# A change to a kernel

A Trainium2 kernel in Tile for eight cores. Each change is traced through the code before it is run; then its result is given, and at the end why.

## The inputs

From the reference program:

~~~python
kernel_name = 'mk_seq_preln_d1_jaxref_r8_77fbf1'
_drawn_inputs = setup_float32
def setup_float32(seed: int=0):
    np.random.seed(seed)
    _w = jnp.asarray
    def _L0_attn_setup():
        import jax, jax.numpy as jnp
        import numpy as np
        N_HEADS = 16
        key = jax.random.key(0)
        ks = jax.random.split(key, 9)
        B, S, D = (2, 256, 256)
        s = 0.02
        return {'X': jax.random.normal(ks[0], (B, S, D), jnp.float32), 'Wq': jax.random.normal(ks[1], (D, D), jnp.float32) * s, 'bq': jax.random.normal(ks[2], (D,), jnp.float32) * s, 'Wk': jax.random.normal(ks[3], (D, D), jnp.float32) * s, 'bk': jax.random.normal(ks[4], (D,), jnp.float32) * s, 'Wv': jax.random.normal(ks[5], (D, D), jnp.float32) * s, 'bv': jax.random.normal(ks[6], (D,), jnp.float32) * s, 'Wo': jax.random.normal(ks[7], (D, D), jnp.float32) * s, 'bo': jax.random.normal(ks[8], (D,), jnp.float32) * s}
    _L0_attn_in = _L0_attn_setup()
    def _L0_ffn_setup():
        import jax, jax.numpy as jnp
        import numpy as np
        K_TOP = 2
        key = jax.random.key(0)
        k0, k1, k2 = jax.random.split(key, 3)
        B, S, D, E, F = (4, 256, 256, 8, 256)
        x = jax.random.normal(k0, (B, S, D), dtype=jnp.float32)
        Wr = jax.random.normal(k1, (D, E), dtype=jnp.float32) * 0.02
        We = jax.random.normal(k2, (E, D, F), dtype=jnp.float32) * 0.02
        be = jnp.zeros((E, F), dtype=jnp.float32)
        return {'x': x, 'Wr': Wr, 'We': We, 'be': be}
    _L0_ffn_in = _L0_ffn_setup()
    _d = {'L0_attn_X': _L0_attn_in['X'], 'L0_attn_Wq': _L0_attn_in['Wq'], 'L0_attn_bq': _L0_attn_in['bq'], 'L0_attn_Wk': _L0_attn_in['Wk'], 'L0_attn_bk': _L0_attn_in['bk'], 'L0_attn_Wv': _L0_attn_in['Wv'], 'L0_attn_bv': _L0_attn_in['bv'], 'L0_attn_Wo': _L0_attn_in['Wo'], 'L0_attn_bo': _L0_attn_in['bo'], 'L0_ffn_Wr': _L0_ffn_in['Wr'], 'L0_ffn_We': _L0_ffn_in['We'], 'L0_ffn_be': _L0_ffn_in['be']}
    _x0 = _d['L0_attn_X']
    _d['L0_attn_X'] = jax.random.normal(jax.random.fold_in(jax.random.key(0), 1), (1, 2048, 256), dtype=_x0.dtype)
    del _x0
    return _d
def setup_float32(seed=0):
    import zlib
    import numpy as np
    out = dict(_drawn_inputs(seed))
    spreads = {'L0_ffn_be': (0.0, 0.1)}
    factors = {'L0_attn_Wq': 8.0,
     'L0_attn_bq': 8.0,
     'L0_attn_Wk': 8.0,
     'L0_attn_bk': 8.0,
     'L0_attn_Wv': 4.347,
     'L0_attn_bv': 2.722}
    for name, (base, spread) in spreads.items():
        noise = np.random.default_rng([zlib.crc32(name.encode()), seed]).standard_normal(out[name].shape)
        drawn = base * np.exp(spread * noise) if base else spread * noise
        out[name] = jnp.asarray(drawn.astype(out[name].dtype))
    for name, factor in factors.items():
        out[name] = (out[name] * factor).astype(out[name].dtype)
    return out
def setup_inputs():
    return {k: jnp.asarray(v).astype(jnp.bfloat16) for k, v in setup_float32(0).items()}
~~~

## The kernel

This version passes the check below. Parts that the changes do not touch are left out, as marked.

~~~python
import math
from concourse import bass, mybir
from concourse.libnrt import CoreAddress, get_dma_mask_from_physical, logical_to_physical_core_id
F32 = mybir.dt.float32
BF16 = mybir.dt.bfloat16
F16 = mybir.dt.float16
I32 = mybir.dt.int32
ACT = mybir.ActivationFunctionType
ALU = mybir.AluOpType
S, D, H, DH, E = 2048, 256, 16, 16, 8
P = 128
EPS = 1e-5
NEG = -1.0e9
SHIFT = 45.0
DEN_LO, DEN_HI = 1.2e-32, 1.0e33
SAFE = P
def input_shard_spec():
    return {}
def kernel(tc, ins, outs):
    nc = tc.nc
    X = ins["L0_attn_X"][0]
    out = outs[0]
    Wq, Wk, Wv, Wo = (ins["L0_attn_W" + n][:] for n in "qkvo")
    bq, bv, bo = (ins["L0_attn_b" + n][:] for n in "qvo")
    Wr, We, be = (ins["L0_ffn_" + n][:] for n in ("Wr", "We", "be"))
# ... lines 26 to 34 left out
def body(tc, nc, X, out, attn_w, attn_b, ffn, cp, wp, scp, oap, wkp):
    Wq, Wk, Wv, Wo = attn_w
    bq, bv, bo = attn_b
    Wr, We, be = ffn
    V, A, G, T, SP = nc.vector, nc.scalar, nc.gpsimd, nc.tensor, nc.sync
    A.preload_act_table_set("natural_log_exp_and_others")
    xq = [cp.tile([P, D], BF16, name=f"xq{t}") for t in range(2)]
    xk = [cp.tile([P, 4, D], BF16, name="xk0")]
    xs = {n: cp.tile([P, D], BF16, name="xs" + n) for n in ("near", "far")}
    w_sb = {n: cp.tile([P, 2, D], BF16, name=f"w{n}") for n in "qkvo"}
    bqc = cp.tile([P, 2], BF16, name="bqc")
    bvb = cp.tile([P, D], BF16, name="bvb")
    boT = cp.tile([P, 2], BF16, name="boT")
    bo_z = cp.tile([P, D], BF16, name="bo_z")
    wr_sb = cp.tile([P, 2, E], BF16, name="wr_sb")
    we_sb = cp.tile([P, 2, E, D], BF16, name="we_sb")
    be_sb = cp.tile([2 * E, D], BF16, name="be_sb")
    sel = cp.tile([2 * E, E, P], F16, name="sel")
# ... lines 53 to 55 left out
    def wsrc(w):
        return w.rearrange("(a p) d -> p a d", p=P)
    A.dma_start(out=w_sb["q"][:], in_=wsrc(Wq))
    A.dma_start(out=xk[0][:, 0, :], in_=Xk[0][:, 0, :])
    A.dma_start(out=w_sb["k"][:], in_=wsrc(Wk))
# ... lines 61 to 75 left out
    warm = cp.tile([P, 512], BF16, name="warm")
    G.memset(warm[:], 0.0)
    identf = cp.tile([P, P], F16, name="identf")
    identb = cp.tile([P, P], BF16, name="identb")
    for t in (identb, identf):
        G.memset(t[:], 0.0)
        G.affine_select(out=t[:], in_=t[:], compare_op=ALU.not_equal, fill=1.0, base=0,
                        pattern=[[-1, P]], channel_multiplier=1)
    epst = cp.tile([P, 1], F32, name="epst")
    mhalf = cp.tile([P, 1], F32, name="mhalf")
    half = cp.tile([P, 1], F32, name="half")
    for tile, value in ((epst, EPS), (mhalf, -0.5), (half, 0.5)):
        G.memset(tile[:], value)
    hsel = cp.tile([P, 4, 1], F32, name="hsel")
# ... lines 90 to 92 left out
        G.affine_select(out=hsel[sl], in_=hsel[sl], compare_op=ALU.is_ge, fill=0.0, base=0,
                        pattern=[[-16, 4], [0, 1]], channel_multiplier=1)
        G.affine_select(out=hsel[sl], in_=hsel[sl], compare_op=ALU.is_ge, fill=0.0, base=15,
                        pattern=[[16, 4], [0, 1]], channel_multiplier=-1)
    bqf = cp.tile([P, 2], F32, name="bqf")
    W0 = P + 8
    mt = cp.tile([P, W0], F32, name="mt")
    kind = cp.tile([P, P], BF16, name="kind")
    qind = cp.tile([P, 4, 16], BF16, name="qind")
# ... lines 102 to 105 left out
        G.affine_select(out=mt[sl], in_=mt[sl], compare_op=ALU.is_ge, fill=NEG, base=7,
                        pattern=[[-1, W0]], channel_multiplier=8)
        G.affine_select(out=qind[sl], in_=qind[sl], compare_op=ALU.not_equal, fill=1.0, base=0,
                        pattern=[[0, 4], [-1, 16]], channel_multiplier=1)
    gpid = G.partition_id()
    G.tensor_copy(out=kind[:], in_=mt[:, bass.ds(7 - gpid, P)])
    G.tensor_copy(out=bqf[:], in_=bqc[:])
    vp = [cp.tile([P, 4, H, 32], BF16, name="vp0")]
    kT_own = {n: cp.tile([P, 2, P], F16, name="kT_own_" + n) for n in xs}
    vp_own = {n: cp.tile([P, H, 32], BF16, name="vp_own_" + n) for n in xs}
    kT_all = {n: cp.tile([P, 8, 2 * P], F16, name="kT_all_" + n) for n in xs}
    vp_all = {n: cp.tile([P, 8, H * 32], BF16, name="vp_all_" + n) for n in xs}
# ... lines 118 to 121 left out
    mine = [cp.tile([P, D], BF16, name=f"mine{t}") for t in range(2)]
    every = [cp.tile([P, 7, D], BF16, name=f"every{t}") for t in range(2)]
    V.memset(vp[0][:, :, :, 16:32], 1.0)
    row0 = cp.tile([P, P], BF16, name="row0")
    ones = cp.tile([P, 1], F16, name="ones")
    G.memset(ones[:], 1.0)
    ok = [cp.tile([P, 4, 4, 1], F16, name=f"ok{t}") for t in range(2)]
    flag = [cp.tile([1, 1], I32, name=f"flag{t}") for t in range(2)]
    wT = {n: cp.tile([P, 2, D], BF16, name=f"wT{n}") for n in "qkvo"}
    def transpose_w(n, eng, early=False):
        if early:
            ps = scp.tile([P, 2, 2, D], BF16, name="sc")[:, 0]
        else:
            ps = wkp.tile([P, 2, D], BF16, name="wk")[:]
        for a in range(2):
            for b in range(2):
                T.transpose(ps[:, b, a * P:(a + 1) * P], w_sb[n][:, a, b * P:(b + 1) * P], identb[:])
        evac(eng, wT[n][:], ps)
    def evac(eng, dst, src):
        if eng is A:
            A.copy(out=dst, in_=src)
        else:
            V.tensor_copy(out=dst, in_=src)
    def stats(*pairs):
        sts = [wp.tile([P, 6], F32, name="st1", bufs=8) for _ in pairs]
        for st, (_, src) in zip(sts, pairs):
            V.bn_stats(out=st[:], in_=src)
        for st, (dst, _) in zip(sts, pairs):
            V.bn_aggr(out=dst, in_=st[:])
    class Norm:
        def __init__(self, n, name):
            self.mv = cp.tile([P, n, 2], F32, name="mv" + name)
            self.r = cp.tile([P, n], F32, name="r" + name)
            self.nm = cp.tile([P, n], F32, name="n" + name)
        def rstd_part(self, lo, hi):
            r = self.r[:, lo:hi]
            G.tensor_scalar(out=r, in0=self.mv[:, lo:hi, 1], scalar1=EPS, scalar2=None, op0=ALU.add)
            G.tensor_tensor(out=r, in0=r, in1=mhalf[:].to_broadcast([P, hi - lo]), op=ALU.pow)
        def nmr(self):
            G.tensor_tensor(out=self.nm[:], in0=self.mv[:, :, 0], in1=self.r[:], op=ALU.mult)
            G.tensor_scalar(out=self.nm[:], in0=self.nm[:], scalar1=-1.0, scalar2=None, op0=ALU.mult)
        def rstd(self, eng=G):
            if eng is G:
                self.rstd_part(0, self.mv.shape[1])
            else:
                A.activation(self.r[:], self.mv[:, :, 1], ACT.Ln, bias=epst[:, 0:1])
                A.activation(self.r[:], self.r[:], ACT.Exp, scale=-0.5)
        def apply(self, eng, i, dst, src):
            if eng is G:
                G.tensor_scalar(out=dst, in0=src, scalar1=self.r[:, i:i + 1], scalar2=self.nm[:, i:i + 1],
                                op0=ALU.mult, op1=ALU.add)
            else:
                eng.tensor_scalar(out=dst, in0=src, scalar1=self.mv[:, i, 0:1], scalar2=self.r[:, i:i + 1],
                                  op0=ALU.subtract, op1=ALU.mult)
    n_first = Norm(2, "f")
    n_k1 = Norm(1, "k01")
# ... lines 178 to 180 left out
    xqh = [cp.tile([P, D], F16, name=f"xqh{t}") for t in range(2)]
    xqT = [cp.tile([P, 2, P], F16, name=f"xqT{t}") for t in range(2)]
    qz = [[cp.tile([P, 4, P], F16, name=f"qz{t}{ch}") for ch in range(2)] for t in range(2)]
    def q_T(t):
        ps = wkp.tile([P, 2, P], F16, name="wk")
        for b in range(2):
            T.transpose(ps[:, b, :], xqh[t][:, b * P:(b + 1) * P], identf[:])
        V.tensor_copy(out=xqT[t][:], in_=ps[:])
    def q_proj(t):
        ps = wkp.tile([P, 2, 1, P], F32, name="wk")
        for ch in range(2):
            for b in range(2):
                T.matmul(ps[:, ch, 0, :], lhsT=wT["q"][:, b, ch * P:(ch + 1) * P], rhs=xqT[t][:, b, :],
                         start=(b == 0), stop=(b == 1))
        return ps
    def q_pad(t, ch, ps):
        V.scalar_tensor_tensor(
            out=qz[t][ch][:], in0=ps[:, ch].to_broadcast([P, 4, P]), scalar=bqf[:, ch:ch + 1],
            in1=hsel[:].to_broadcast([P, 4, P]), op0=ALU.add, op1=ALU.mult)
    xh = [[cp.tile([P, D], F16, name=f"xh{j}") for j in range(4 * q, 4 * q + 4)] for q in range(1)]
    xT = [cp.tile([P, 2, 4 * P], F16, name=f"xT{q}") for q in range(1)]
    kT = [cp.tile([P, 2, 4 * P], F16, name=f"kT{q}") for q in range(1)]
    def key_T(q, lo, hi, eng=V):
        n = hi - lo
        ps = wkp.tile([P, 2, n * P], F16, name="wk")
        for i in range(n):
            for b in range(2):
                T.transpose(ps[:, b, i * P:(i + 1) * P], xh[q][lo + i][:, b * P:(b + 1) * P], identf[:])
        evac(eng, xT[q][:, :, lo * P:hi * P], ps[:])
    def key_k(q, ch, lo=0, hi=4, eng=V):
        chs = [ch] if ch is not None else [0, 1]
        n = hi - lo
        ps = wkp.tile([P, len(chs), n * P], F32, name="wk")
        for i, c in enumerate(chs):
            for b in range(2):
                T.matmul(ps[:, i], lhsT=wT["k"][:, b, c * P:(c + 1) * P], rhs=xT[q][:, b, lo * P:hi * P],
                         start=(b == 0), stop=(b == 1))
        evac(eng, kT[q][:, chs[0]:chs[-1] + 1, lo * P:hi * P], ps[:])
    def key_v(q, lo, hi):
        n = hi - lo
        ps = wkp.tile([P, n, H, DH], F32, name="wk")
        for i in range(n):
            for b in range(2):
                T.matmul(ps[:, i], lhsT=xT[q][:, b, (lo + i) * P:(lo + i + 1) * P], rhs=wT["v"][:, b, :],
                         start=(b == 0), stop=(b == 1))
        V.tensor_tensor(
            out=vp[q][:, lo:hi, :, 0:16], in0=ps[:],
            in1=bvb[:].rearrange("p (o h d) -> p o h d", o=1, d=DH).to_broadcast([P, n, H, DH]), op=ALU.add)
    xh_own = {n: cp.tile([P, D], F16, name="xh_own_" + n) for n in xs}
    xT_own = {n: cp.tile([P, 2, P], F16, name="xT_own_" + n) for n in xs}
    def own_stats(n):
        stats((n_own[n].mv[:, 0, :], xs[n][:]))
        n_own[n].rstd()
        G.memset(vp_own[n][:, :, 16:32], 1.0)
    def own_norm(n):
        n_own[n].apply(V, 0, xh_own[n][:], xs[n][:])
    def own_T(n):
        ps = wkp.tile([P, 2, P], F16, name="wk")
        for b in range(2):
            T.transpose(ps[:, b, :], xh_own[n][:, b * P:(b + 1) * P], identf[:])
        V.tensor_copy(out=xT_own[n][:], in_=ps[:])
    def own_k(n):
        ps = wkp.tile([P, 2, P], F32, name="wk")
        for c in range(2):
            for b in range(2):
                T.matmul(ps[:, c], lhsT=wT["k"][:, b, c * P:(c + 1) * P], rhs=xT_own[n][:, b, :],
                         start=(b == 0), stop=(b == 1))
        V.tensor_copy(out=kT_own[n][:], in_=ps[:])
    def own_v(n):
        ps = wkp.tile([P, H, DH], F32, name="wk")
        for b in range(2):
            T.matmul(ps[:], lhsT=xT_own[n][:, b, :], rhs=wT["v"][:, b, :], start=(b == 0), stop=(b == 1))
        V.tensor_tensor(out=vp_own[n][:, :, 0:16], in0=ps[:], in1=bvb[:].rearrange("p (h d) -> p h d", d=DH),
                        op=ALU.add)
    spin_ps = []
    def spin(n, width=512):
        ps = spin_ps[-1]
        for _ in range(n * 512 // width):
            T.matmul(ps[:, 0:width], lhsT=warm[:, 0:P], rhs=warm[:, 0:width], start=True, stop=True,
                     skip_group_check=True)
    def keep_warm(n, tile, start=False):
        for _ in range(n):
            T.matmul(tile[:, 2:4], lhsT=warm[:, 0:P], rhs=warm[:, 0:256].rearrange("p (a b) -> p a b", a=2),
                     start=start, stop=True, skip_group_check=True)
    spin_ps.append(oap.tile([P, 4, P], F32, name="oacc1")[:].rearrange("p a b -> p (a b)"))
    spin(5, 32)
    stats((n_first.mv[:, 1, :], xk[0][:, 0, :]))
    transpose_w("q", A, True)
    stats((n_first.mv[:, 0, :], xq[0][:]))
    n_first.rstd(A)
    transpose_w("k", A, True)
    stats((n_k1.mv[:, 0, :], xk[0][:, 1, :]))
    n_k1.rstd()
# ... lines 274 to 285 left out
    q_pad(0, 0, ps_q)
    key_k(0, None, 0, 1, A)
    q_pad(0, 1, ps_q)
    G.memset(bo_z[:], 0.0)
# ... lines 290 to 293 left out
    cen = cp.tile([P, 2, D], BF16, name="cen")
    ov = out[0].rearrange("(t p c) d -> t p c d", t=2, c=8)
    opened = {}
    colls = {
        "keys": tc.collective(replica_groups=[list(range(8))], sems=2,
                              shared_outs=[d[n][:] for n in xs for d in (kT_all, vp_all)]),
        "rows": tc.collective(replica_groups=[list(range(8))], sems=2, shared_outs=[e[:] for e in every]),
    }
    def open_coll(name):
        opened[name] = colls[name].__enter__()
    def close_coll(name):
        colls[name].__exit__(None, None, None)
    def zero_slots(t):
        G.memset(every[t][:], 0.0)
    increments = {n: 0 for n in xs}
    def share_k(n):
        cc = opened["keys"]
        increments[n] += cc.remote_dma_broadcast_einops(
            kT_all[n][:], kT_own[n][:].rearrange("p c k -> p (c k)"), remote_sem=cc.sems[n == "far"],
            repeat="R p f -> S p R f")
    def share_v(n):
        cc = opened["keys"]
        increments[n] += cc.remote_dma_broadcast_einops(
            vp_all[n][:], vp_own[n][:].rearrange("p h d -> p (h d)"), remote_sem=cc.sems[n == "far"],
            repeat="R p f -> S p R f")
    def receive(n):
        cc = opened["keys"]
        cc.wait_inc(cc.sems[n == "far"], increments[n], acquire=[kT_all[n][:], vp_all[n][:]])
    def centering():
        G.memset(cen[:], -1.0 / D)
        for a in range(2):
            G.affine_select(out=cen[:, a], in_=cen[:, a], compare_op=ALU.not_equal, fill=1.0 - 1.0 / D, base=P * a,
                            pattern=[[-1, D]], channel_multiplier=1)
    def selectors():
        G.memset(sel[:], 0.0)
        G.affine_select(out=sel[:], in_=sel[:], compare_op=ALU.not_equal, fill=1.0, base=-E,
                        pattern=[[-1, E], [0, P]], channel_multiplier=1)
    def send(t):
        cc = opened["rows"]
        for arm in tc.SwitchCoreId([mybir.EngineType.Pool], n=128):
            rank = arm.logical % 8
            base = arm.logical - rank
            dst = logical_to_physical_core_id(base, arm.node_id_4)
            if rank:
                peer = CoreAddress.from_physical(dst)
                cc.remote_dma(
                    every[t][:, rank - 1, :], mine[t][:], remote_sem=cc.sems[t], pid=peer.pnc,
                    routing_id=peer.rid, dma_engine_mask=get_dma_mask_from_physical(arm.pa.phys, dst))
            else:
                cc.wait_entry_barrier(synchronizes=[every[t][:]])
                inc = 0
                for r in range(1, 8):
                    src = logical_to_physical_core_id(base + r, arm.node_id_4)
                    inc += get_dma_mask_from_physical(src, dst).bit_count()
                cc.wait_inc(cc.sems[t], inc, acquire=[every[t][:]])
    oacc = [oap.tile([P, 4, P], F32, name=f"oacc{t}") for t in range(2)]
    def head_of(g, m):
        return (g // 2) * 8 + 2 * m + (g % 2)
    def one(t, j):
        w = P - max(16 * j - P * t, 0)
        return [(t, j, w, (0, 1))] if w <= 64 else [(t, j, w, (0,)), (t, j, w, (1,))]
    def mix(*blocks):
        return [u for b in blocks for u in b]
# ... lines 357 to 360 left out
    def scores(u):
# ... lines 362 to 364 left out
        ps = scp.tile([P, 2, 512], F32, name="sc")
        for ci, ch in enumerate(chs):
            for rt in range(2):
                rows = slice(64 * rt, 64 * rt + 64)
                o = ps[:, rt, ci * 4 * w:(ci + 1) * 4 * w].rearrange("p (a w) -> p a w", w=w)
                if j < 4:
                    keys = kT[0][rows, ch, jj * P:(jj + 1) * P]
                else:
                    keys = kT_of["near"][rows, j - 4, ch, :] if j < 8 else kT_of["far"][rows, j - 8, ch, :]
                T.matmul(o, lhsT=keys, rhs=qz[t][ch][rows, :, P - w:P],
                         start=(ci == 0), stop=not diag, skip_group_check=True)
                if diag:
                    T.matmul(o[:, :, 0:16], lhsT=kind[rows, :], rhs=qind[rows, :, :],
                             start=False, stop=True, skip_group_check=True)
        units_ps[u] = ps
        if u >= 2:
            exps(u)
    units_ps = {}
    def exps(u):
        t, j, w, chs = units[u]
        ps = units_ps.pop(u)
        n = len(chs)
        pt = wp.tile([P, 2, 4 * n * w], BF16, name="pt", bufs=12)
        A.activation(pt[:], ps[:, :, 0:4 * n * w], ACT.Exp, scale=0.25, bias=-SHIFT)
        ptiles[u] = pt
    started = set()
    def pv(u):
        t, j, w, chs = units[u]
        q, jj = divmod(j, 4)
        pt = ptiles.pop(u)
        if j < 4:
            vals = vp[0][:, j]
        else:
            vals = vp_of["near"][:, j - 4] if j < 8 else vp_of["far"][:, j - 8]
        for ci, ch in enumerate(chs):
            for gi in range(2):
                for m in range(4):
                    rt, a = m // 2, 2 * (m % 2) + gi
                    key = (t, m)
                    lo = ci * 4 * w + a * w
                    T.matmul(oacc[t][32 * m:32 * m + 32, 2 * ch + gi, P - w:P],
                             lhsT=vals[:, head_of(2 * ch + gi, m), :], rhs=pt[:, rt, lo:lo + w],
                             start=key not in started, stop=True, skip_group_check=True)
                    started.add(key)
    class Tail:
        def __init__(self, t, tag=""):
            self.t = t
            self.tag = tag
            mk = lambda shape, dt, name: cp.tile(shape, dt, name=f"{name}_{t}{tag}")
            self.tr = {}
            self.oT = mk([P, 2, P], BF16, "oT")
            self.x2 = mk([P, D], F32, "x2")
            self.mv = mk([P, 2], F32, "mv")
            self.rs = mk([P, 1], F32, "rs")
            self.sd = mk([P, 1], F32, "sd")
            self.ve = mk([P, 1], F32, "ve")
            self.x2T = mk([P, 2, P], F16, "x2T")
            self.mx = mk([P, 8], F32, "mx")
            self.sub = mk([P, E + 6], F32, "sub")
            self.top = mk([P, 8], F32, "top")
# ... lines 425 to 429 left out
            self.ng = 2 * E if not t and not tag else E
            self.numS = mk([P, self.ng], F16, "numS")
            self.den = mk([P, 1], F32, "den")
            self.rd = mk([P, 1], F32, "rd")
            self.gT = mk([self.ng, P], F16, "gT")
        def norm(self, b0, b1, tr=None):
            t, n = self.t, b1 - b0
            given = tr is not None
            if not given:
                tr = cp.tile([P, 4, n, 32], F32, name=f"tr{t}{b0}")
            rec = cp.tile([P, 4, n, 1], F32, name=f"rec{t}{b0}{self.tag}")
            on = cp.tile([P, 2, n, 2, 16], BF16, name=f"on{t}{b0}{self.tag}")
            if given:
                pass
            elif n == 4:
                V.transpose(out=tr[:].rearrange("p g b r -> p (g b r)"),
                            in_=oacc[t][:].rearrange("p g q -> p (g q)"))
            else:
                V.transpose(out=tr[:].rearrange("p g b r -> p g (b r)"), in_=oacc[t][:, :, 32 * b0:32 * b1])
            V.reciprocal(out=rec[:], in_=tr[:, :, :, 16:17])
            self.tr[b0] = tr
            for gp in range(2):
                V.tensor_tensor(
                    out=on[:, gp].rearrange("p b g d -> p g b d"), in0=tr[:, 2 * gp:2 * gp + 2, :, 0:16],
                    in1=rec[:, 2 * gp:2 * gp + 2].to_broadcast([P, 2, n, 16]), op=ALU.mult)
            if n == 4:
                V.transpose(out=self.oT[:].rearrange("p g q -> p (g q)"),
                            in_=on[:].rearrange("p h b g d -> p (h b g d)"))
            else:
                V.transpose(out=self.oT[:, :, 32 * b0:32 * b1], in_=on[:].rearrange("p h b g d -> p h (b g d)"))
        def check(self, b0, b1):
            den = self.tr[b0][:, :, :, 16:17]
            dst = ok[self.t][:, :, b0:b1]
            V.scalar_tensor_tensor(out=dst, in0=den, scalar=DEN_HI, in1=den, op0=ALU.min, op1=ALU.is_equal)
            V.scalar_tensor_tensor(out=dst, in0=den, scalar=DEN_LO, in1=dst, op0=ALU.is_ge, op1=ALU.mult)
        def pre_outT(self, pool, name):
            self.psT_t = pool.tile([P, 4, P], F32, name=name)
            self.psT = self.psT_t[:, 0:2]
            for b in range(2):
                sl = slice(b * P, (b + 1) * P)
                T.matmul(self.psT[:, b], lhsT=xqc[self.t][:, sl], rhs=identf[:], start=(b == 0), stop=False,
                         skip_group_check=True)
                for a in range(2):
                    T.matmul(self.psT[:, b], lhsT=cen[:, a, sl], rhs=boT[:, a:a + 1].to_broadcast([P, P]),
                             start=False, stop=False, skip_group_check=True)
        def projT(self):
            for b in range(2):
                for gp in range(2):
                    T.matmul(self.psT[:, b], lhsT=woc[:, gp, b * P:(b + 1) * P], rhs=self.oT[:, gp, :],
                             start=False, stop=(gp == 1), skip_group_check=True)
        def evacT(self, eng=V):
            evac(eng, self.x2T[:], self.psT)
        def pre_out(self, ps):
            self.psa = ps
            T.matmul(self.psa, lhsT=identb[:], rhs=xq[self.t][:], start=True, stop=False)
            T.matmul(self.psa, lhsT=row0[:], rhs=bo_z[:], start=False, stop=False)
        def proj(self):
            for gp in range(2):
                T.matmul(self.psa, lhsT=self.oT[:, gp, :], rhs=wT["o"][:, gp, :], start=False, stop=(gp == 1))
        def stat(self):
            stats((self.mv[:], self.psa))
        def keep(self, eng=V):
            evac(eng, self.x2[:], self.psa)
        def rstd(self, eng=G):
            if eng is A:
                A.activation(self.ve[:], self.mv[:, 1:2], ACT.Ln, bias=epst[:, 0:1])
                A.activation(self.rs[:], self.ve[:], ACT.Exp, scale=-0.5)
                A.activation(self.sd[:], self.ve[:], ACT.Exp, scale=0.5)
                return
            G.tensor_scalar(out=self.ve[:], in0=self.mv[:, 1:2], scalar1=EPS, scalar2=None, op0=ALU.add)
            for out, power in ((self.rs, mhalf), (self.sd, half)):
                G.tensor_tensor(out=out[:], in0=self.ve[:], in1=power[:], op=ALU.pow)
        def logits(self):
            ps = wkp.tile([P, 64], F32, name="wk")
            self.psl = ps[:, 0:E]
            self.psg = ps[0:1, 16:32]
            for b in range(2):
                T.matmul(self.psl, lhsT=self.x2T[:, b, :], rhs=wr_sb[:, b, :],
                         start=(b == 0), stop=(b == 1))
        def count(self):
            T.matmul(self.psg, lhsT=ones[:], rhs=ok[self.t][:].rearrange("p g b o -> p (g b o)"),
                     start=True, stop=True)
        def guard(self):
            V.tensor_reduce(out=flag[self.t][:], in_=self.psg, op=ALU.min, axis=mybir.AxisListType.X)
        def route_a(self):
            V.max(out=self.mx[:], in_=self.psl)
            V.tensor_scalar(out=self.sub[:, 0:E], in0=self.psl, scalar1=self.mx[:, 0:1], scalar2=None,
                            op0=ALU.subtract)
            V.tensor_scalar(out=self.top[:, 0:2], in0=self.mx[:, 0:2], scalar1=self.mx[:, 0:1], scalar2=None,
                            op0=ALU.subtract)
            V.match_replace(out=self.rep[:], in_to_replace=self.top[:], in_values=self.sub[:], imm_value=2.0)
        def route_b(self):
            A.activation(self.el[:], self.sub[:, 0:E], ACT.Exp, scale=self.rs[:, 0:1])
        def route_c(self):
            V.scalar_tensor_tensor(out=self.num[:], in0=self.rep[:, 0:E], scalar=2.0, in1=self.el[:],
                                   op0=ALU.is_equal, op1=ALU.mult)
            G.tensor_tensor(out=self.numS[:, 0:E], in0=self.num[:], in1=self.sd[:].to_broadcast([P, E]), op=ALU.mult)
            if self.ng > E:
                G.tensor_copy(out=self.numS[:, E:self.ng], in_=self.num[:])
        def route_d(self):
            V.tensor_reduce(out=self.den[:], in_=self.num[:], op=ALU.add, axis=mybir.AxisListType.X)
            V.reciprocal(out=self.rd[:], in_=self.den[:])
            V.tensor_tensor(out=self.rd[:], in0=self.rd[:], in1=self.rs[:], op=ALU.mult)
        def gate_T(self, eng=V, ps=None):
            if ps is None:
                ps = wkp.tile([self.ng, P], F16, name="wk")[:]
            T.transpose(ps, self.numS[:], identf[:])
            evac(eng, self.gT[:], ps)
        def expert_mm(self, ep, ps):
            for b in range(2):
                T.matmul(ps, lhsT=self.x2T[:, b, :],
                         rhs=we_sb[:, b, 2 * ep:2 * ep + 2, :].rearrange("p e f -> p (e f)"),
                         start=(b == 0), stop=(b == 1))
        def bias_mm(self, ps, start=True):
            T.matmul(ps, lhsT=self.gT[:], rhs=be_sb[0:self.ng], start=start, stop=True, skip_group_check=True)
    woc = cp.tile([P, 2, D], F16, name="woc")
    xqc = [cp.tile([P, D], F16, name=f"xqc{t}") for t in range(2)]
    nmean = [cp.tile([P, 1], F32, name=f"nmean{t}") for t in range(2)]
    def center_x(t):
        mean = (n_first if t == 0 else n_q1).mv[:, 0, 0:1]
        G.tensor_scalar(out=nmean[t][:], in0=mean, scalar1=-1.0, scalar2=None, op0=ALU.mult)
        G.tensor_scalar(out=xqc[t][:], in0=xq[t][:], scalar1=nmean[t][:, 0:1], scalar2=None, op0=ALU.add)
    def center_w():
        ps = wkp.tile([P, 2, D], F32, name="wk")
        for b in range(2):
            for a in range(2):
                T.matmul(ps[:, b], lhsT=w_sb["o"][:, a, b * P:(b + 1) * P], rhs=cen[:, a], start=(a == 0),
                         stop=(a == 1))
        V.tensor_copy(out=woc[:], in_=ps[:])
    tails = [Tail(0), Tail(1)]
    t0, t1 = tails
    def pre_outT_of(tl):
        tl.pre_outT(oap, "oacc0")
    def pre_out_of(tl):
        tl.pre_out(wkp.tile([P, D], F32, name="wk")[:])
    def projT_of(tl):
        tl.projT()
        tl.evacT()
    def proj_of(tl):
        if tl.tag:
            pre_out_of(tl)
        tl.proj()
        tl.stat()
        tl.keep()
    def logits_of(tl):
        tl.logits()
        if not tl.tag:
            tl.count()
        tl.route_a()
        if not tl.tag:
            tl.guard()
    def gates_of(tl):
        tl.route_b()
        tl.route_c()
        tl.route_d()
    def bias_of(tl):
        ps = wkp.tile([P, D], F32, name="wk")
        tl.bias_mm(ps[:])
        if tl.t and tl.tag:
            V.tensor_tensor(out=gsum[0], in0=ps[:], in1=tl.acc[:], op=ALU.add)
            V.tensor_copy(out=t1.rd[:], in_=tl.rd[:])
            V.tensor_copy(out=t1.x2[:], in_=tl.x2[:])
            return
        nxt = wp.tile([P, D], F32, name="acc")
        V.tensor_tensor(out=nxt[:], in0=ps[:], in1=tl.acc[:], op=ALU.add)
        V.scalar_tensor_tensor(out=mine[tl.t][:], in0=nxt[:], scalar=tl.rd[:, 0:1], in1=tl.x2[:],
                               op0=ALU.mult, op1=ALU.add)
    def expert_of(tl, ep):
        ps_t = oap.tile([P, 4, P], F32, name=f"oacc{1 - tl.t if tl.tag else 0}")
        ps = ps_t[:].rearrange("p a b -> p (a b)").rearrange("p (e f) -> p e f", f=D)
        tl.expert_mm(ep, ps.rearrange("p e f -> p (e f)"))
        for k in range(2):
            e = 2 * ep + k
            nxt = wp.tile([P, D], F32, name="acc")
            if e == 0:
                V.tensor_scalar(out=nxt[:], in0=ps[:, k, :], scalar1=tl.num[:, 0:1], scalar2=None, op0=ALU.mult)
            else:
                V.scalar_tensor_tensor(out=nxt[:], in0=ps[:, k, :], scalar=tl.num[:, e:e + 1], in1=tl.acc[:],
                                       op0=ALU.mult, op1=ALU.add)
            tl.acc = nxt
    gb = cp.tile([P, E, 1, P], F16, name="gb")
    xg = cp.tile([P, E, 2, P], F16, name="xg")
    t0_ps = []
    def gates_over_rows(lo):
        ps = wkp.tile([P, 4, 1, P], F32, name="wk")
        for e in range(lo, lo + 4):
            T.matmul(ps[:, e - lo, 0], lhsT=sel[:, e], rhs=t0.gT[:], start=True, stop=True)
        V.tensor_copy(out=gb[:, lo:lo + 4], in_=ps[:])
    def gate_inputs(lo):
        V.tensor_tensor(out=xg[:, lo:lo + 4], in0=t0.x2T[:].unsqueeze(1).to_broadcast([P, 4, 2, P]),
                        in1=gb[:, lo:lo + 4].to_broadcast([P, 4, 2, P]), op=ALU.mult)
    def gated_bias():
        tile = oap.tile([P, 4, P], F32, name="oacc0")
        t0_ps.extend((tile[:].rearrange("p a b -> p (a b)")[:, 0:D], tile))
        t0.bias_mm(t0_ps[0])
    def gated_experts(lo, hi):
        for e in range(lo, hi):
            for b in range(2):
                T.matmul(t0_ps[0], lhsT=xg[:, e, b, :], rhs=we_sb[:, b, e, :], start=False,
                         stop=(e == E - 1 and b == 1), skip_group_check=True)
    def gated_sum():
        V.scalar_tensor_tensor(out=mine[0][:], in0=t0_ps[0], scalar=t0.rd[:, 0:1], in1=t0.x2[:],
                               op0=ALU.mult, op1=ALU.add)
    def exact(t):
        with tc.sbuf_pool(name=f"exact{t}", bufs=1) as xp:
            exact_body(t, xp)
    def exact_body(t, xp):
        wide = (t + 1) * 1024
        mtx = xp.tile([P, wide + 8], F32, name=f"mtx{t}")
        mask = xp.tile([P, wide], F32, name=f"mask{t}")
        G.memset(mtx[:], 0.0)
        G.affine_select(out=mtx[:], in_=mtx[:], compare_op=ALU.is_ge, fill=NEG, base=7 + 1024 * t,
                        pattern=[[-1, wide + 8]], channel_multiplier=8)
        G.tensor_copy(out=mask[:], in_=mtx[:, bass.ds(7 - gpid, wide)])
        qa = xp.tile([P, 2, 4, P], F16, name=f"qa{t}")
        for ch in range(2):
            G.tensor_copy(out=qa[:, ch], in_=qz[t][ch][:])
        tr = cp.tile([P, 4, 4, 32], F32, name=f"trx{t}")
        scx = scp.tile([P, 2, 512], F32, name="sc")
        with tc.For_i(0, 2) as ch:
            with tc.For_i(0, 2) as gi:
                qs = xp.tile([P, 2, 1, P], F16, name=f"qs{t}")
                ks = xp.tile([P, 1, wide], F16, name=f"ks{t}")
                vs = xp.tile([P, wide // P, 1, 4, 1, 32], BF16, name=f"vs{t}")
# ... lines 654 to 669 left out
                acc = oap.tile([P, 4, P], F32, name=f"oacc{1 - t}")
                for m in range(4):
                    rt = m // 2
                    rows = slice(64 * rt, 64 * rt + 64)
                    sx = xp.tile([P, wide], F32, name=f"sx{t}")
                    for i in range(t + 1):
                        ps = scx
                        for k in range(2):
                            T.matmul(ps[:, k], lhsT=qs[rows, m % 2, 0, :],
                                     rhs=ks[rows, 0, 512 * (2 * i + k):512 * (2 * i + k + 1)], start=True, stop=True)
                        V.tensor_tensor(
                            out=sx[:, 1024 * i:1024 * i + 1024], in0=ps[:].rearrange("p a b -> p (a b)"),
                            in1=mask[:, 1024 * i:1024 * i + 1024], op=ALU.add)
                    top = xp.tile([P, 1], F32, name="topx")
                    V.tensor_reduce(out=top[:], in_=sx[:], op=ALU.max, axis=mybir.AxisListType.X)
                    V.tensor_scalar(out=top[:], in0=top[:], scalar1=-0.25, scalar2=None, op0=ALU.mult)
                    px = xp.tile([P, wide], BF16, name=f"px{t}")
                    A.activation(px[:], sx[:], ACT.Exp, scale=0.25, bias=top[:, 0:1])
                    for i in range(wide // 512):
                        ps = wkp.tile([P, 4, P], BF16, name="wk")
                        for k in range(4):
                            T.transpose(ps[:, k], px[:, 512 * i + P * k:512 * i + P * k + P], identb[:])
                        pT = xp.tile([P, 4, P], BF16, name="pTx")
                        V.tensor_copy(out=pT[:], in_=ps[:])
                        for k in range(4):
                            T.matmul(acc[32 * m:32 * m + 32, 0, :],
                                     lhsT=vs[:, 4 * i + k, 0, m, 0, :], rhs=pT[:, k],
                                     start=(i == 0 and k == 0), stop=True, skip_group_check=True)
                V.transpose(out=tr[:, bass.ds(2 * ch + gi, 1)].rearrange("p g b r -> p (g b r)"), in_=acc[:, 0, :])
        tl = Tail(t, "x")
        tl.norm(0, 4, tr)
        tl.pre_outT(oap, f"oacc{1 - t}")
        tl.projT()
        tl.evacT()
        proj_of(tl)
        tl.rstd()
        logits_of(tl)
        gates_of(tl)
        for ep in range(4):
            expert_of(tl, ep)
        tl.gate_T()
        bias_of(tl)
    five = (mybir.EngineType.SP, mybir.EngineType.PE, mybir.EngineType.DVE, mybir.EngineType.Activation, mybir.EngineType.Pool)
    safe_of = {}
    gsum = []
    def load_flag(t):
        safe_of[t] = nc.values_load(flag[t][:], engines=five, min_val=0, max_val=P)
    def fallback(t):
        safe = safe_of[t]
        with tc.If(safe >= SAFE, preferred_fallthrough_block=False) as is_safe:
            pass
        with is_safe.Else():
            exact(t)
    bg = {}
    def at(p, f, *a):
        bg.setdefault(p, []).append((f, a))
    def q1_proj():
        ps = q_proj(1)
        q_pad(1, 0, ps)
        q_pad(1, 1, ps)
    for p, (mid, end) in {
        1: ([(own_T, "near"), (q_T, 1)], [(own_k, "near"), (q1_proj,), (share_k, "near"), (centering,)]),
        2: ([(own_v, "near"), (share_v, "near"), (center_x, 0), (center_x, 1)], []),
        3: ([(key_v, 0, 0, 2)], [(key_v, 0, 2, 4), (own_stats, "far"), (selectors,)]),
        4: ([(own_norm, "far")], []),
        5: ([(own_T, "far"), (transpose_w, "o", V)], [(receive, "near")]),
        6: ([(own_k, "far"), (share_k, "far")], []),
        7: ([(own_v, "far"), (share_v, "far")], []),
        8: ([(center_w,)], [(t0.norm, 0, 4), (t0.check, 0, 4)]),
        9: ([(pre_out_of, t0)], []),
        10: ([(pre_outT_of, t0)], [(receive, "far")]),
        11: ([(projT_of, t0), (proj_of, t0), (t0.rstd,)], [(logits_of, t0)]),
        12: ([(t0.route_b,), (t0.route_c,), (t0.route_d,)], [(t0.gate_T,), (close_coll, "keys")]),
        13: ([(gates_over_rows, 0), (gate_inputs, 0), (gates_over_rows, 4), (gate_inputs, 4)],
             [(zero_slots, 0), (zero_slots, 1), (open_coll, "rows")]),
        14: ([(gated_bias,), (gated_experts, 0, 1)], []),
        15: ([(gated_experts, 1, 2)], []),
        16: ([(gated_experts, 2, 3)], []),
        17: ([(load_flag, 0)], [(t1.norm, 0, 2), (t1.check, 0, 2)]),
    }.items():
        for part, steps in enumerate((mid, end)):
            for f, *a in steps:
                at(2 * p + part, f, *a)
    scores(0)
    exps(0)
    key_T(0, 1, 2)
    spin(1, 128)
    scores(1)
    exps(1)
    for i in (2, 3):
        n_k0.apply(V, i - 2, xh[0][i][:], xk[0][:, i, :])
    key_k(0, None, 1, 2)
    open_coll("keys")
    stats((n_q1.mv[:, 0, :], xq[1][:]))
    n_q1.rstd()
# ... lines 765 to 776 left out
    for p in range(1, n_u // 2):
        for u in (2 * p + 2, 2 * p + 3):
            if u < n_u:
                scores(u)
            if u % 2 == 0:
                for f, a in bg.pop(2 * p, []):
                    f(*a)
                if p in warming:
                    keep_warm(warming[p], wkp.tile([P, 4, P], F32, name="wk") if p < 10 else t0.psT_t,
                              p < 10)
        if p == n_u // 2 - 1:
            gated_experts(3, 6)
        for u in lagging.get(p, (2 * p, 2 * p + 1)):
            pv(u)
            if u == n_u - 2:
                gated_experts(6, 8)
                gated_sum()
        for f, a in bg.pop(2 * p + 1, []):
            f(*a)
    t1.pre_out(scp.tile([P, 2, 512], F32, name="sc")[:, 0, 0:D])
    t1.pre_outT(oap, "oacc0")
    t1.norm(2, 4)
    fallback(0)
    send(0)
    SP.dma_start(out=ov[0][:, 0:1], in_=mine[0][:].rearrange("p (o d) -> p o d", o=1))
    SP.dma_start(out=ov[0][:, 1:8], in_=every[0][:])
    keep_warm(5, t1.psT_t)
    t1.projT()
    t1.proj()
    t1.evacT(A)
    t1.stat()
    t1.check(2, 4)
    t1.rstd(A)
    t1.logits()
    def bank(ps):
        return ps.rearrange("p (e f) -> p e f", f=D)
    pse = []
    for ep in range(4):
        if ep == 2:
            ps = oap.tile([P, 4, P], F32, name="oacc0")[:].rearrange("p a b -> p (a b)")
        elif ep == 1:
            ps = scp.tile([P, 2, 512], F32, name="sc")[:, 0]
        else:
            ps = wkp.tile([P, 512], F32, name="wk")[:]
        pse.append(bank(ps))
        if ep == 3:
            t1.route_b()
            t1.keep(A)
            t1.route_c()
            t1.guard()
        t1.expert_mm(ep, ps)
        if ep == 0:
            t1.route_a()
            t1.count()
    gsum.append(oap.tile([P, 4, P], F32, name="oacc1")[:].rearrange("p a b -> p (a b)")[:, 0:D])
    tmp = [cp.tile([P, D], BF16, name=f"tmp{e}") for e in range(E)]
    gT_ps = scp.tile([P, 2, 1024], F16, name="sc")[0:E, 0, 0:P]
    acc = None
    T.transpose(gT_ps, t1.numS[:], identf[:])
    for k in range(4):
        ea, ev = (0, 1, 4, 5)[k], (2, 3, 6, 7)[k]
        A.activation(tmp[ea][:], pse[ea // 2][:, ea % 2, :], ACT.Copy, scale=t1.num[:, ea:ea + 1])
        if acc is None:
            V.tensor_scalar(out=tmp[ev][:], in0=pse[ev // 2][:, ev % 2, :], scalar1=t1.num[:, ev:ev + 1],
                            scalar2=None, op0=ALU.mult)
        else:
            V.scalar_tensor_tensor(out=tmp[ev][:], in0=pse[ev // 2][:, ev % 2, :], scalar=t1.num[:, ev:ev + 1],
                                   in1=acc[:], op0=ALU.mult, op1=ALU.add)
        acc = tmp[ev]
        T.matmul(gsum[0], lhsT=identb[:], rhs=tmp[ea][:], start=(k == 0), stop=False, skip_group_check=True)
        if k == 1:
            A.copy(out=t1.gT[:], in_=gT_ps)
        if k == 2:
            t1.bias_mm(gsum[0], start=False)
    T.matmul(gsum[0], lhsT=identb[:], rhs=acc[:], start=False, stop=True, skip_group_check=True)
    load_flag(1)
    t1.route_d()
    fallback(1)
    V.scalar_tensor_tensor(out=mine[1][:], in0=gsum[0], scalar=t1.rd[:, 0:1], in1=t1.x2[:],
                           op0=ALU.mult, op1=ALU.add)
    send(1)
    close_coll("rows")
    SP.dma_start(out=ov[1][:, 0:1], in_=mine[1][:].rearrange("p (o d) -> p o d", o=1))
    SP.dma_start(out=ov[1][:, 1:8], in_=every[1][:])
~~~

## The check

Each version is built for the chip and then run in the instruction-level simulator with its race detector on. The run must end, and the outputs must be finite and agree with the reference within bounds. A version can fail by a data race, a semaphore race, a deadlock, NaN or inf, wrong values, a read of memory that it has not written, or a refusal by the build. The simulator fills memory that was never written with NaN and refuses most reads of bytes that still belong to an earlier tile. Tile gives a tile its slot at its first write; tiles of one tag take their slots in the order in which the code first writes them, while other ready work may be reordered; a deadlock over slots is found when the kernel is built.

## Change 1, to the kernel above

~~~diff
--- before.py
+++ after.py
@@ -412,6 +412,7 @@
             self.tag = tag
             mk = lambda shape, dt, name: cp.tile(shape, dt, name=f"{name}_{t}{tag}")
             self.tr = {}
+            self.psg = None
             self.oT = mk([P, 2, P], BF16, "oT")
             self.x2 = mk([P, D], F32, "x2")
             self.mv = mk([P, 2], F32, "mv")
@@ -459,9 +460,11 @@
                 V.transpose(out=self.oT[:, :, 32 * b0:32 * b1], in_=on[:].rearrange("p h b g d -> p h (b g d)"))
         def check(self, b0, b1):
             den = self.tr[b0][:, :, :, 16:17]
-            dst = ok[self.t][:, :, b0:b1]
-            V.scalar_tensor_tensor(out=dst, in0=den, scalar=DEN_HI, in1=den, op0=ALU.min, op1=ALU.is_equal)
-            V.scalar_tensor_tensor(out=dst, in0=den, scalar=DEN_LO, in1=dst, op0=ALU.is_ge, op1=ALU.mult)
+            low = cp.tile([P, 4, b1 - b0, 1], F16, name=f"low{self.t}{b0}")
+            high = cp.tile([P, 4, b1 - b0, 1], F16, name=f"high{self.t}{b0}")
+            G.tensor_scalar(out=low[:], in0=den, scalar1=DEN_LO, scalar2=None, op0=ALU.is_ge)
+            G.tensor_scalar(out=high[:], in0=den, scalar1=DEN_HI, scalar2=None, op0=ALU.is_le)
+            G.tensor_tensor(out=ok[self.t][:, :, b0:b1], in0=low[:], in1=high[:], op=ALU.mult)
         def pre_outT(self, pool, name):
             self.psT_t = pool.tile([P, 4, P], F32, name=name)
             self.psT = self.psT_t[:, 0:2]
@@ -502,7 +505,8 @@
         def logits(self):
             ps = wkp.tile([P, 64], F32, name="wk")
             self.psl = ps[:, 0:E]
-            self.psg = ps[0:1, 16:32]
+            if self.psg is None:
+                self.psg = ps[0:1, 16:32]
             for b in range(2):
                 T.matmul(self.psl, lhsT=self.x2T[:, b, :], rhs=wr_sb[:, b, :],
                          start=(b == 0), stop=(b == 1))
@@ -628,8 +632,9 @@
                 T.matmul(t0_ps[0], lhsT=xg[:, e, b, :], rhs=we_sb[:, b, e, :], start=False,
                          stop=(e == E - 1 and b == 1), skip_group_check=True)
     def gated_sum():
-        V.scalar_tensor_tensor(out=mine[0][:], in0=t0_ps[0], scalar=t0.rd[:, 0:1], in1=t0.x2[:],
-                               op0=ALU.mult, op1=ALU.add)
+        ffn = cp.tile([P, D], F32, name="ffn0")
+        A.activation(ffn[:], t0_ps[0], ACT.Copy, scale=t0.rd[:, 0:1])
+        G.tensor_tensor(out=mine[0][:], in0=ffn[:], in1=t0.x2[:], op=ALU.add)
     def exact(t):
         with tc.sbuf_pool(name=f"exact{t}", bufs=1) as xp:
             exact_body(t, xp)
@@ -739,13 +744,12 @@
         9: ([(pre_out_of, t0)], []),
         10: ([(pre_outT_of, t0)], [(receive, "far")]),
         11: ([(projT_of, t0), (proj_of, t0), (t0.rstd,)], [(logits_of, t0)]),
-        12: ([(t0.route_b,), (t0.route_c,), (t0.route_d,)], [(t0.gate_T,), (close_coll, "keys")]),
-        13: ([(gates_over_rows, 0), (gate_inputs, 0), (gates_over_rows, 4), (gate_inputs, 4)],
-             [(zero_slots, 0), (zero_slots, 1), (open_coll, "rows")]),
-        14: ([(gated_bias,), (gated_experts, 0, 1)], []),
-        15: ([(gated_experts, 1, 2)], []),
-        16: ([(gated_experts, 2, 3)], []),
-        17: ([(load_flag, 0)], [(t1.norm, 0, 2), (t1.check, 0, 2)]),
+        12: ([], [(t0.route_b,), (t0.route_c,), (t0.route_d,), (close_coll, "keys")]),
+        13: ([(t0.gate_T,)], [(zero_slots, 0), (zero_slots, 1), (open_coll, "rows")]),
+        14: ([(gates_over_rows, 0), (gate_inputs, 0), (gates_over_rows, 4), (gate_inputs, 4)], []),
+        15: ([(gated_bias,)], []),
+        16: ([(gated_experts, 0, 1)], []),
+        17: ([(gated_experts, 1, 2), (load_flag, 0)], [(t1.norm, 0, 2), (t1.check, 0, 2)]),
     }.items():
         for part, steps in enumerate((mid, end)):
             for f, *a in steps:
@@ -785,28 +789,32 @@
                     keep_warm(warming[p], wkp.tile([P, 4, P], F32, name="wk") if p < 10 else t0.psT_t,
                               p < 10)
         if p == n_u // 2 - 1:
-            gated_experts(3, 6)
+            gated_experts(2, 4)
         for u in lagging.get(p, (2 * p, 2 * p + 1)):
             pv(u)
             if u == n_u - 2:
-                gated_experts(6, 8)
-                gated_sum()
+                gated_experts(4, 5)
         for f, a in bg.pop(2 * p + 1, []):
             f(*a)
     t1.pre_out(scp.tile([P, 2, 512], F32, name="sc")[:, 0, 0:D])
-    t1.pre_outT(oap, "oacc0")
+    t1.pre_outT(wkp, "wk")
     t1.norm(2, 4)
+    t1.check(2, 4)
+    gated_experts(5, 8)
+    gated_sum()
     fallback(0)
     send(0)
     SP.dma_start(out=ov[0][:, 0:1], in_=mine[0][:].rearrange("p (o d) -> p o d", o=1))
     SP.dma_start(out=ov[0][:, 1:8], in_=every[0][:])
-    keep_warm(5, t1.psT_t)
+    keep_warm(2, t1.psT_t)
     t1.projT()
     t1.proj()
     t1.evacT(A)
     t1.stat()
-    t1.check(2, 4)
     t1.rstd(A)
+    gsum_t = oap.tile([P, 4, P], F32, name="oacc1")
+    gsum.append(gsum_t[:].rearrange("p a b -> p (a b)")[:, 0:D])
+    t1.psg = gsum_t[0:1, 2, 0:16]
     t1.logits()
     def bank(ps):
         return ps.rearrange("p (e f) -> p e f", f=D)
@@ -828,27 +836,23 @@
         if ep == 0:
             t1.route_a()
             t1.count()
-    gsum.append(oap.tile([P, 4, P], F32, name="oacc1")[:].rearrange("p a b -> p (a b)")[:, 0:D])
     tmp = [cp.tile([P, D], BF16, name=f"tmp{e}") for e in range(E)]
     gT_ps = scp.tile([P, 2, 1024], F16, name="sc")[0:E, 0, 0:P]
-    acc = None
     T.transpose(gT_ps, t1.numS[:], identf[:])
     for k in range(4):
-        ea, ev = (0, 1, 4, 5)[k], (2, 3, 6, 7)[k]
+        ea, ev = (0, 1, 4, 6)[k], (2, 3, 5, 7)[k]
         A.activation(tmp[ea][:], pse[ea // 2][:, ea % 2, :], ACT.Copy, scale=t1.num[:, ea:ea + 1])
-        if acc is None:
+        if k < 2:
             V.tensor_scalar(out=tmp[ev][:], in0=pse[ev // 2][:, ev % 2, :], scalar1=t1.num[:, ev:ev + 1],
                             scalar2=None, op0=ALU.mult)
         else:
             V.scalar_tensor_tensor(out=tmp[ev][:], in0=pse[ev // 2][:, ev % 2, :], scalar=t1.num[:, ev:ev + 1],
-                                   in1=acc[:], op0=ALU.mult, op1=ALU.add)
-        acc = tmp[ev]
+                                   in1=tmp[k][:], op0=ALU.mult, op1=ALU.add)
         T.matmul(gsum[0], lhsT=identb[:], rhs=tmp[ea][:], start=(k == 0), stop=False, skip_group_check=True)
-        if k == 1:
-            A.copy(out=t1.gT[:], in_=gT_ps)
-        if k == 2:
-            t1.bias_mm(gsum[0], start=False)
-    T.matmul(gsum[0], lhsT=identb[:], rhs=acc[:], start=False, stop=True, skip_group_check=True)
+    A.copy(out=t1.gT[:], in_=gT_ps)
+    T.matmul(gsum[0], lhsT=identb[:], rhs=tmp[5][:], start=False, stop=False, skip_group_check=True)
+    T.matmul(gsum[0], lhsT=identb[:], rhs=tmp[7][:], start=False, stop=False, skip_group_check=True)
+    t1.bias_mm(gsum[0], start=False)
     load_flag(1)
     t1.route_d()
     fallback(1)
~~~

### Trace

1. Hunks in order.
 - `Tail.__init__`: sets `self.psg = None`.
 - `check`: two VectorE ops become three Pool ops, with new `cp` tiles `low{t}{b0}` and `high{t}{b0}`.
 - `logits`: keeps a preset `psg`.
 - `gated_sum`: ScalarE reads `t0_ps[0]` into a new `ffn0`, and Pool adds `x2` into `mine[0]`.
 - Table `bg`: the t0 gate work moves one or two positions later.
 - Main loop: expert ranges become 2–4 and 4–5.
 - After the loop: `t1.pre_outT` moves from tag `oacc0` to `wk`; `check(2, 4)`, `gated_experts(5, 8)` and `gated_sum()` come before `fallback(0)`; `keep_warm` goes from 5 to 2; `gsum_t` (tag `oacc1`) is taken before `logits`, and `t1.psg` lies in it.
 - Final sum: new pairs `ea`/`ev`, two partial chains, the `gT` copy and bias matmul after the loop.

2. `check`. Are its operands legal and written? `den` is `self.tr[b0][:, :, :, 16:17]`, an SBUF fp32 tile from `norm`. Each call follows its `norm`: t0 (0,4) at position 8, t1 (0,2) at 17, t1 (2,4) after `t1.norm(2, 4)`. No Pool operand is in PSUM. The names used are low00, low10 and low12, with their high twins, all distinct; tagged tails never call `check`. `den >= 1.2e-32` times `den <= 1e33` gives 1 or 0, and a NaN gives 0 in both forms. For t1 the slices `b0:b1` = 0:2 and 2:4 fill `ok[1]` before `count`. The Pool chain stays in its own partitions, and Tile generates the waits.

3. `gated_sum`. `A.activation(ffn[:], t0_ps[0], ACT.Copy, scale=t0.rd[:, 0:1])` reads PSUM on ScalarE, which is allowed, with a per-partition scale as `tmp` already uses. The Pool add takes two SBUF tiles, fp32, and writes bf16 `mine[0]`. `ffn0` costs 1 KiB per partition. The sum `num/den * rs` scale plus `x2` is the old formula. Its place before `fallback(0)` matters: in the Else branch `bias_of` overwrites `mine[0]` by VectorE, later in program order, so the exact result wins. `send(0)` reads `mine[0]` by DMA afterwards, a dependency Tile tracks on the tile.

4. Accumulation order of t0's experts. `gated_bias` at 15 mid is the start=True matmul. Then e=0 at 16, e=1 at 17 mid, 2–3 at the last p, 4 at `u == n_u - 2`, 5–7 after the loop: eight experts, each once. If the last p is 17, `bg.pop(34)` runs within the scores loop, before `gated_experts(2, 4)`. The stop flag falls on e=7, b=1, the last one issued. `lagging` and `n_u` are left out.

5. The moved t0 chain. `route_c` (12 end) writes `numS`; `gate_T` (13 mid) makes `gT`; `gates_over_rows` (14 mid) makes `gb`; `gate_inputs` makes `xg`; experts begin at 16. Each reader comes after its writer. Does `keep_warm` on `t0.psT_t` for p >= 10 meet the new `oacc0` tile? The new tile now begins at 15 instead of 14, so any old warming position is further from it.

6. Slots of `oacc0`. `t0_ps` now lives until ScalarE reads it in `gated_sum`. `t1.psT_t` no longer asks for that slot. The next first write is pse[2], at ep=2. `exact(0)` uses `oacc1`, since `f"oacc{1 - t}"` and `expert_of` with a tag give 1. `oacc[1]` has been read by `t1.norm(2, 4)` before the fallback. No holder waits on its successor.

7. Slots of `wk`. The pool sizes are in left-out lines; take two slots, as the 8 banks suggest (two `sc` of two banks, two `oacc`, two `wk`). `t1.psT_t` holds one through `fallback(0)`. Can `exact(0)` then starve? Its printed `wk` tiles are the `px` transpose (copied to `pTx`), `psa` (released by `keep`), logits (`route_a`), the `gate_T` tile (copied), and the bias tile. Each is read out before the next is written, so one slot serves. Lines 654–669 are not visible. After the branch: logits takes slot two; `pse[0]` takes slot one after `evacT(A)`; `pse[3]` takes slot two after `route_a`. No cycle shows.

8. `wk` bank bits for `t1.pre_outT`. The b=0 matmul with start=True clears the whole bank; b=1 finds clear bits and overwrites; `keep_warm` on columns 2:4 adds zero products there. `projT` adds to columns 0:2. `psT_t` is [P,4,P], 2 KiB, one bank, same as before.

9. `psg` in the `gsum` bank. `count` with start=True writes partition 0, columns 256–271; `guard` reads at ep=3. Then k=0 with start=True clears bits over the bank. Is the flag data lost? The Trainium skill's PSUM page says a first matmul clears only bits, never unwritten bytes, and `guard` is earlier anyway. `count` comes before every `gsum` matmul in TensorE's in-order stream, so it cannot clear a partial sum. `t0` and the exact tails keep `psg` None until `logits`, so they use their own `ps`.

10. Slots of `oacc1`. First writes in code order, after the `spin` tile: `oacc[1]`, exact(0)'s tiles, then `gsum_t` at `count`. `exact(1)` uses `oacc0`, whose pse[2] is already consumed, and writes `gsum[0]` in `bias_of` after the final matmuls. Nothing takes `oacc1` under it.

11. The final sum by hand. k=0: tmp0, tmp2. k=1: tmp1, tmp3. k=2: tmp4, tmp5 = e5 + `tmp[2]`. k=3: tmp6, tmp7 = e7 + `tmp[3]`. TensorE adds tmp0, 1, 4, 6, then 5 and 7: all eight experts once. `gT` is copied before `bias_mm`, which carries stop=True. Rounding of the bf16 chains is no longer than before.

12. New bank sharing: at k=2 ScalarE reads pse[2][:,0] and VectorE pse[2][:,1], one bank; likewise pse[3] at k=3. Earlier each bank had one reader. The Trainium skill's PSUM page states that ScalarE-read with VectorE-read of one bank and quadrant collides. Are these two reads ordered? Both access one Tile tensor, and Tile serializes any same-bank pair of two engines within a tensor, reads included. That costs time, not correctness.

13. `gT_ps` needs an `sc` slot: `psa` is released by `keep(A)`, pse[1] by VectorE's k=1 read. Neither waits on the transpose. Pool's `check` work precedes `send(0)`, so rank 0's wait there holds none of it.

14. Weighing: no fault follows from the printed lines. The riskiest new access is the two-engine read of pse[2] and pse[3], closed by Tile's bank tracking on the `pse` tiles; next is the `wk` slot held across `fallback(0)`, closed by `exact_body` consuming its `wk` tiles one after another. The forecast is a pass, with the unseen lines as residual risk.

Verdict before the run: it passes the check (chance of passing: 79 in 100).

### Result

The version deadlocked.

~~~text
concourse.bass_interp.DeadlockException: Deadlock detected!
Tile wk_1521 (needed by I-1459, BassTileConditionalBlock from kernel.py::724) is waiting for a slot of tag 'wk' (without tag= or offset=, a tile's tag is its name) of pool 'wk' (bufs=2); only 1 of that tag's slots is held (by wk_1430), but this control-flow block can't start until as many are free as its body uses.
If the tiles on a line above must be live at the same time, raise bufs= for their tag or give some of them another tag.
Core 0, ins I-1736, BassTileSwitchBlock from kernel.py::333 deadlocked waiting for instruction I-1734, InstTensorScalarPtr from kernel.py::599 to complete in instruction I-1736
Core 0, ins I-1736, BassTileSwitchBlock from kernel.py::333 deadlocked waiting for instruction I-1459, BassTileConditionalBlock from kernel.py::724 to start in instruction I-1736
Core 0, ins I-1881, InstDMACopy from kernel.py::807 deadlocked waiting for instruction I-1734, InstTensorScalarPtr from kernel.py::599 to complete in instruction I-1881
Core 0, ins I-1881, InstDMACopy from kernel.py::807 deadlocked waiting for instruction I-1459, BassTileConditionalBlock from kernel.py::724 to start in instruction I-1881
Core 0, ins I-1882, InstDMACopy from kernel.py::808 deadlocked waiting for instruction I-1767, InstRemoteWaitInc from kernel.py::348 to complete in instruction I-1882
Core 0, ins I-1882, InstDMACopy from kernel.py::808 deadlocked waiting for instruction I-1789, InstRemoteWaitInc from kernel.py::348 to complete in instruction I-1882
Core 0, ins I-1882, InstDMACopy from concourse/kerne
~~~

## Trying a fix

The If block I-1459 (`kernel.py::724`, `fallback(0)`) cannot start: its body needs both slots of tag `wk` (bufs=2), and wk_1430 holds one. In code order that holder can only be `t1.psT_t`, since the change made `t1.pre_outT(wkp, "wk")` run before `fallback(0)`, while `t1.evacT(A)` frees the tile after it. One free slot is less than two. Step 7's argument that one slot serves is wrong: the block needs its slots free before it starts. I-1736 (`send(0)`) and I-1881 wait for I-1734, the `mine[0]` write of `bias_of` inside the block; I-1882 waits for the switch's `cc.wait_inc`. The last line is cut. As long as the body needs both slots, the repair must leave `wk` empty at the block. Moving `pre_outT` behind it keeps the new tag. `fallback(1)` has no `wk` tile with a later reader.

~~~diff
--- before.py
+++ after.py
@@ -798,5 +798,4 @@
             f(*a)
     t1.pre_out(scp.tile([P, 2, 512], F32, name="sc")[:, 0, 0:D])
-    t1.pre_outT(wkp, "wk")
     t1.norm(2, 4)
     t1.check(2, 4)
@@ -807,4 +806,5 @@
     SP.dma_start(out=ov[0][:, 0:1], in_=mine[0][:].rearrange("p (o d) -> p o d", o=1))
     SP.dma_start(out=ov[0][:, 1:8], in_=every[0][:])
+    t1.pre_outT(wkp, "wk")
     keep_warm(2, t1.psT_t)
     t1.projT()
~~~

First writes of one tag follow code order, so `t1.psT_t` now takes its `wk` slot after the block's tiles, and both slots are free at `fallback(0)`. Afterwards `logits` takes the second, `pse[0]` the first after `evacT(A)`, and `pse[3]` the second after `route_a`. `psa` held one `sc` slot across the block before too. The remaining risk is a second fault that the deadlock hid, in the Pool check or the final sum; a pass is likely. Chance of passing: 86 in 100.

The patched version passed the check.

The run confirms that with `t1.pre_outT` behind `fallback(0)` the block gets its `wk` slots and the check passes; the patched version was not run on a chip. The patch cures the fault and keeps the tag `wk`. It gives up the matmuls of `t1.pre_outT` running before the block, beside `t1.norm(2, 4)`. No other printed place needs mending.

## Why change 1 failed

The rule that decides the case comes from the message: a control-flow block "can't start until as many are free as its body uses". It is a condition on the start of the block, so the order in which the body reads its tiles out does not matter to it. Before the change `t1.pre_outT(oap, "oacc0")` was safe at that place, because `exact(0)` draws `f"oacc{1 - t}"`, that is `oacc1`, and leaves `oacc0` alone.

On a chip. The build stops while the instructions are being ordered, so no program exists and nothing reaches a chip.

The trace in hindsight. Step 7 went wrong. It asked the right question and saw that the tile "holds one through `fallback(0)`", then closed with "Each is read out before the next is written, so one slot serves." That treats it as enough that tiles inside the branch take slots one at a time from whatever is free.

The printed code showed the risk: the step itself assumed two slots and listed five `wk` tiles of the body, and `t1.evacT(A)` stands after `fallback(0)`. Step 14 repeated the false closure for its second-riskiest access. Step 6 compared the branch's `oacc1` with `oacc0`, and so had the argument that protected the old placement, but did not ask what the move gave up. The patched version passed with the rest of the change in place, so the run showed no second fault.

To carry over. When a change makes a tile live across a conditional block, compare the slots left free under its tag with all the slots that the tiles made in the block's body use, because the block needs them free before it starts even if its tiles are consumed one after another.
